# A change to a kernel

A Trainium2 kernel in raw Bass. Each change is traced through the code before it is run; then its result is given, and at the end why.

## The inputs

From the reference program:

~~~python
kernel_name = 'mk_decoder_preln_d1_seqx_r8_2d7449'
~~~

The reference program's inputs, by name, type and shape:

~~~text
x: float32 [2, 256, 512]
ctx_4096: float32 [2, 512, 512]
L0_attn_norm_w: float32 [512]
L0_attn_in_proj_w: float32 [18560, 512]
L0_attn_conv_w: float32 [10240, 4]
L0_attn_conv_b: float32 [10240]
L0_attn_dt_bias: float32 [128]
L0_attn_A_log: float32 [128]
L0_attn_Dp: float32 [128]
L0_attn_gnorm_w: float32 [8192]
L0_attn_out_proj_w: float32 [512, 8192]
L0_xattn_x1_scale: float32 [1]
L0_xattn_x1_zp: float32 [1]
L0_xattn_x2_scale: float32 [1]
L0_xattn_x2_zp: float32 [1]
L0_ffn_W_up: float32 [512, 512]
L0_ffn_gate_w: float32 [4, 512]
L0_ffn_expert_bias: float32 [4]
L0_ffn_lora_A: float32 [4, 8, 512]
L0_ffn_lora_B: float32 [4, 512, 8]
~~~

## The kernel

This version passes the check below. Parts that the changes do not touch are left out, as marked.

~~~python
from contextlib import ExitStack
import numpy as np
import concourse.bass as bass
from concourse import mybir
P = 128
D_MODEL = 512
KT = D_MODEL // P
TOK = 512
BLK = TOK // P
SEQS, SEQ = 2, 256
GROUPS = 8
PAIRS = 8
# ... lines 13 to 19 left out
HALF = PAIRS // 2
# ... lines 21 to 23 left out
EPS = 1e-5
MASKED = -1e30
EXPERTS, RANK = 4, 8
LORA = EXPERTS * RANK
# ... lines 28 to 35 left out
CREDIT = 2
O_CREDIT = 2 * BLK
A_CREDIT = BLK
def decoder_program(nc, x, w_in, conv_tab, d_tab, gn_tab, nw_tab, dtb_tab, alog_tab, w_out, ctx_in,
# ... lines 40 to 43 left out
    with ExitStack() as stack:
        def sem(name):
            return stack.enter_context(nc.semaphore(name))
# ... lines 47 to 49 left out
        def put(name, shape, dt, at=None):
            size = int(np.prod(shape[1:])) * (2 if dt == BF16 else 4)
            where = top[0] if at is None else at[0]
            t = nc.alloc_sbuf_tensor_at(name, shape, dt, offset=where)
            place[name] = where
            if at is None:
                top[0] = where + (size + 31) // 32 * 32
            else:
                at[0] = where + (size + 31) // 32 * 32
            return t
        acc = put("acc", [P, BLK, D_MODEL], F32)
        ident = put("ident", [P, P], F32)
        ident_bf = put("ident_bf", [P, P], BF16)
        mask_bf = put("mask_bf", [P, BLK, P], BF16)
        ones_f = put("ones_f", [P, 2], F32)
        half_f = put("half_f", [P, BLK], F32)
# ... lines 66 to 80 left out
        rstd_g = put("rstd_g", [P, BLK], F32)
        stats = put("stats", [P, BLK, 6], F32)
        mv = put("mv", [P, BLK, 2], F32)
        var_e = put("var_e", [P, BLK], F32)
        rstd_t = put("rstd_t", [P, BLK], F32)
# ... lines 86 to 104 left out
        o_part = put("o_part", [P, BLK, D_MODEL], F32)
# ... lines 106 to 114 left out
        y_hi = put("y_hi", [P, PAIRS, TOK], F32R)
        y_lo = put("y_lo", [P, PAIRS, TOK], F32R)
        wo_hi = put("wo_hi", [P, PAIRS, D_MODEL], F32R)
        wo_lo = put("wo_lo", [P, PAIRS, D_MODEL], F32R)
        assert top[0] <= nc.sbuf_usable_end, (top[0], nc.sbuf_usable_end)
        at = [place["y_hi"]]
# ... lines 121 to 143 left out
        both = put("both", [P, BLK], F32, at)
        assert at[0] <= top[0]
        at = [place["h_hi"]]
        ctx_raw = put("ctx_raw", [P, SEQS, KT, D_MODEL], F32, at)
        lvl2 = put("lvl2", [P, SEQS, KT, D_MODEL], BF16, at)
        wup = put("wup", [P, KT, D_MODEL], F32, at)
        wz = put("wz", [P, KT, LORA + EXPERTS], F32, at)
        ones_bf = put("ones_bf", [P, P], BF16, at)
        inv = put("inv", [P, 2], F32, at)
        shift = put("shift", [P, 2], F32, at)
        s12 = put("s12", [P, 4], F32, at)
        rsum = put("rsum", [P, BLK], F32, at)
        assert at[0] <= place["y_hi"]
        at = [place["hid"]]
        n_t = put("n_t", [P, BLK, D_MODEL], F32, at)
        assert at[0] <= place["b_t"]
        at = [place["decay"]]
# ... lines 161 to 177 stand in the diff
        n_lo = put("n_lo", [P, KT, TOK], F32R, at)
        assert at[0] <= top[0]
        ps_p = [stack.enter_context(nc.psum_tensor(f"ps_p{i}", [P, TOK], F32)) for i in range(2)]
        ps_a = stack.enter_context(nc.psum_tensor("ps_a", [P, 2, TOK], F32))
        ps_t = stack.enter_context(nc.psum_tensor("ps_t", [P, TOK], F32))
# ... lines 183 to 190 stand in the diff
        w_in_s = [sem(f"w_in{i}") for i in range(WRING)]
        wo_in_s = [sem(f"wo_in{i}") for i in range(2)]
        rows_out = sem("rows_out")
        rows_in = [sem(f"rows_in{i}") for i in range(2)]
        ctx_in = [sem(f"ctx_in{s}") for s in range(SEQS)]
        ffn_in = sem("ffn_in")
# ... lines 197 to 231 left out
        y_lo_made = sem("y_lo_made")
# ... lines 233 to 237 left out
        wo_lo_made = sem("wo_lo_made")
        ss_summed = sem("ss_summed")
        ss_kept = sem("ss_kept")
        rstd_made = sem("rstd_made")
        o_made = sem("o_made")
        o_kept = sem("o_kept")
        o_added = sem("o_added")
        vec_chain = sem("vec_chain")
        scales_set = sem("scales_set")
        lvl2_made = sem("lvl2_made")
        var_set = sem("var_set")
        rstd_set = sem("rstd_set")
        lvl1_made = sem("lvl1_made")
        lvl1_turned = sem("lvl1_turned")
        lvl1_kept = sem("lvl1_kept")
        col_summed = sem("col_summed")
        col_kept = sem("col_kept")
        row_summed = sem("row_summed")
        rows_kept = sem("rows_kept")
        x_made = sem("x_made")
        n_made = sem("n_made")
        n_turned = sem("n_turned")
        affine_made = sem("affine_made")
        shift_set = sem("shift_set")
        n_hi_made = sem("n_hi_made")
# ... lines 263 to 269 stand in the diff
        f_made = sem("f_made")
        out_made = sem("out_made")
        def past(eng, s, count):
            if isinstance(count, int) and count < 1:
                return
            eng.wait_ge(s, count)
        def following(g, u, by):
            return (g + (u + by) // PAIRS, (u + by) % PAIRS)
        def exists(last, u, by):
            return not last or u + by < PAIRS
        def run_steps(eng, step):
            for u in range(HALF):
                step(0, u, False, True)
            with eng.Fori(0, GROUPS - 1) as g:
                for u in range(HALF, PAIRS):
                    step(g, u, False, False)
                for u in range(HALF):
# ... lines 287 to 297 left out
        def turn_bank(k):
            return ps_t if k % 2 == 0 else ps_y
        def turn_bank_bf(k):
            return turn_bank(k)[:, 0:TOK // 2].bitcast(BF16)
# ... lines 302 to 305 left out
        last_group = GROUPS - 1
# ... lines 307 to 309 left out
        def _(sp):
# ... lines 311 to 326 left out
            for b in range(BLK):
                sp.dma_start(xt[:, b], x_blocks[:, b]).then_inc(x_in[b], 16)
            sp.dma_start(wdt_raw[:], w_in[TILES * GROUPS]).then_inc(wdt_in, 16)
            for dst, src in ((nw, nw_tab), (dtb, dtb_tab), (alog, alog_tab), (conv_all, conv_tab)):
                sp.dma_start(dst[:], src).then_inc(tabs_in, 16)
            for t in range(WRING):
                load_w(0, t)
            for dst, src in ((d_all, d_tab), (gn_all, gn_tab)):
                sp.dma_start(dst[:], src).then_inc(tabs_in, 16)
            sp.dma_start(cst[:], consts.to_broadcast([P, 8])).then_inc(tabs_in, 16)
            for t in range(WRING, 2 + 2 * LEAD + WRING):
                load_w(0, t)
            sp.wait_ge(vec_pre, V_ACS_SPLIT)
# ... lines 340 to 342 left out
            sp.wait_ge(rows_out, 32)
# ... lines 344 to 349 left out
            def step(g, u, last, first):
# ... lines 351 to 354 left out
                if exists(last, u, 2):
                    load_wo(*following(g, u, 2))
                if exists(last, u, LEAD):
                    load_w(*weights_ahead(g, u, 1))
                    if u == 5 and not last or u == 6:
# ... lines 360 to 364 left out
            run_steps(sp, step)
            sp.wait_ge(proj_made, TILES * GROUPS)
            sp.wait_ge(w_lo_made, TILES * GROUPS + 2)
            for s_w in range(WRING):
                sp.wait_ge(w_in_s[s_w], 16 * ((TILES * GROUPS + 4 - s_w) // WRING + 1))
            for b in range(SEQS):
                sp.dma_start(ctx_raw[:, b], ctx_tiles[:, b]).then_inc(ctx_in[b], 16)
# ... lines 372 to 378 stand in the diff
            sp.wait_ge(stored, 16 * BLK)
        @block.gpsimd
        def _(pool):
            nc.gpsimd.memset(half_f[:], -0.5).then_inc(pool_pre, 1)
            for i, ap in enumerate((ident, ident_bf, mask_bf)):
                nc.gpsimd.memset(ap[:], 0.0).then_inc(pool_pre, 1)
# ... lines 385 to 387 left out
            for ap in (ident, ident_bf):
# ... lines 389 to 393 left out
            pool.sem_inc(cdec_made, CREDIT)
            pool.sem_inc(y_lo_made, CREDIT)
            pool.wait_ge(vec_pre, V_VAR)
            nc.gpsimd.tensor_tensor(rstd_t[:], var_e[:], half_f[:], ALU.pow).then_inc(pool_pre, 1)
            pool.wait_ge(vec_pre, V_MS)
            nc.gpsimd.tensor_tensor(rms[:], ms_e[:], half_f[:], ALU.pow).then_inc(pool_pre, 1)
# ... lines 400 to 403 left out
            def c_decayed(g, u):
# ... lines 405 to 407 left out
                pool.wait_ge(y_made, CREDIT + PAIRS * g + u - 1)
                for h in range(2):
                    ins = nc.gpsimd.tensor_tensor(c_dec[:, u % 2, h], eacs[:, u % 2, h], c_cur[:], ALU.mult)
                ins.then_inc(cdec_made, 1)
            def low_part(g, u):
                pool.wait_ge(y_hi_made, PAIRS * g + u + 1)
                pool.wait_ge(o_made, free_slot(g, u))
                nc.gpsimd.tensor_tensor(y_lo[:, u, :], yg[:, u % 2, :], y_hi[:, u, :].bitcast(F32),
                                        ALU.subtract).then_inc(y_lo_made, 1)
            def norm(g):
                pool.wait_ge(ss_kept, g + 1)
                pool.wait_ge(o_added, A_CREDIT + 2 * BLK * g)
                nc.gpsimd.tensor_tensor(rstd_g[:], ss_g[:], half_f[:], ALU.pow).then_inc(rstd_made, 1)
            c_decayed(0, 0)
            def step(g, u, last, first):
                if exists(last, u, 1):
                    c_decayed(*following(g, u, 1))
                low_part(g, u)
                if u == 0 and not first:
# ... lines 427 to 441 stand in the diff
            act.sem_inc(prev_made, CREDIT)
            act.wait_ge(wdt_in, 16)
            nc.scalar.activation(wdt_hi[:], wdt_raw[:], ACT.Copy).then_inc(act_pre, 1)
            def hi_part(p, t):
                act.wait_ge(w_in_s[t % WRING], 96 * p + 16 * (t // WRING + 1))
                past(act, proj_made, TILES * p + t - WRING + 1)
                nc.scalar.activation(w_hi[:, t % WRING, :], w_raw[:, t % WRING, :],
                                     ACT.Copy).then_inc(w_hi_made, 1)
            act.wait_ge(pool_pre, G_CONST + 2)
            for b in range(BLK):
                act.wait_ge(vec_pre, V_ACC + b)
                nc.scalar.activation(hs[:, b, :], acc[:, b, :], ACT.Copy, scale=rms[:, b:b + 1]
# ... lines 454 to 464 left out
            nc.scalar.activation(dt_abs[:], ps_x[:], ACT.Abs, bias=dtb[:, 0:1]).then_inc(act_pre, 1)
# ... lines 466 to 483 left out
            def exp_rows(g, u):
                act.wait_ge(acs_spread, PAIRS * g + u + 1)
                act.wait_ge(cdec_made, CREDIT + PAIRS * g + u - 1)
# ... lines 487 to 489 left out
            def exp_decay(g, u):
# ... lines 491 to 493 left out
                act.wait_ge(y_made, CREDIT + PAIRS * g + u - 1)
# ... lines 495 to 500 left out
            def keep_state(g, u):
                act.wait_ge(state_made, CREDIT + PAIRS * g + u + 1)
                act.wait_ge(y_made, CREDIT + PAIRS * g + u - 1)
                nc.scalar.copy(prev[:, u % 2], ps_x[:, 0:2 * P].rearrange("n (b c) -> n b c", b=SEQS)
                               ).then_inc(prev_made, 1)
            def high_and_square(g, u):
                act.wait_ge(yg_made, PAIRS * g + u + 1)
                act.wait_ge(o_made, free_slot(g, u))
                nc.scalar.activation(y_hi[:, u, :], yg[:, u % 2, :], ACT.Copy).then_inc(y_hi_made, 1)
                act.wait_ge(ysum_made, CREDIT + PAIRS * g + u - 1)
                nc.scalar.activation(ysq[:, u % 2, :], yg[:, u % 2, :], ACT.Square).then_inc(ysq_made, 1)
            def hi_part_out(g, u):
# ... lines 513 to 515 left out
                act.wait_ge(o_made, free_slot(g, u))
                nc.scalar.activation(wo_hi[:, u, :], wo_raw[:, u % 2, :], ACT.Copy,
                                     scale=gn_g[:, u:u + 1]).then_inc(wo_hi_made, 1)
            def keep_bc(g):
# ... lines 520 to 524 left out
                act.wait_ge(cdec_made, CREDIT + PAIRS * g)
                nc.scalar.copy(c_cur[:], c_t[:].rearrange("n (b c i) -> n b c i", b=SEQS, c=2)[:, :, 1, :]
                               ).then_inc(c_copied, 1)
            def keep_half(g, b):
                act.wait_ge(o_made, O_CREDIT + 2 * BLK * g + b + 1)
                nc.scalar.copy(o_part[:, b, :], ps_o[:]).then_inc(o_kept, 1)
# ... lines 531 to 557 left out
            def step(g, u, last, first):
# ... lines 559 to 584 left out
                if u >= HALF:
                    keep_half(g, u - HALF)
                if near:
                    keep_state(*nxt)
                if ahead:
                    tanh_gate(p, v)
                if u == 5 and not last:
                    hi_part(g + 1, 2)
# ... lines 593 to 621 stand in the diff
            pe.sem_inc(state_made, CREDIT)
            pe.sem_inc(o_made, O_CREDIT)
            pe.sem_inc(ss_summed, 1)
            def three(bank, stat_hi, stat_lo, mov_hi, mov_lo, first, last):
                nc.tensor.matmul(bank, stat_hi, mov_hi, start=first, stop=False)
                nc.tensor.matmul(bank, stat_lo, mov_hi, start=False, stop=False)
                return nc.tensor.matmul(bank, stat_hi, mov_lo, start=False, stop=last)
            pe.wait_ge(pool_pre, G_CONST)
            for k in range(KT):
                for b in range(BLK):
                    if k == 0:
                        pe.wait_ge(act_pre, A_HS + b)
                    ins = nc.tensor.transpose(h_banks[k][:, b * P:(b + 1) * P],
                                              hs[:, b, k * P:(k + 1) * P], ident[:])
# ... lines 636 to 676 left out
            def spread(g, u):
                pe.wait_ge(rows_in[u % 2], 32 * HALF * g + 32 * (u // 2 + 1))
# ... lines 679 to 690 left out
            def states(g, u):
# ... lines 692 to 695 left out
                else:
                    pe.wait_ge(prev_made, CREDIT + PAIRS * g + u)
# ... lines 698 to 703 left out
            def scan(g, u):
                pe.wait_ge(m_made, PAIRS * g + u + 1)
                pe.wait_ge(hc_made, PAIRS * g + u + 1)
                pe.wait_ge(prev_made, CREDIT + PAIRS * g + u + 1)
                pe.wait_ge(cdec_made, CREDIT + PAIRS * g + u + 1)
# ... lines 709 to 735 left out
            def sum_squares(g):
                pe.wait_ge(ysum_made, CREDIT + PAIRS * g + PAIRS)
                if not (isinstance(g, int) and g == last_group):
                    pe.wait_ge(prev_made, CREDIT + PAIRS * g + PAIRS + 1)
                for b in range(BLK):
                    ins = nc.tensor.matmul(ps_x[:, b:b + 1], ysum[:, b * P:(b + 1) * P], ones_f[:, 0:1],
                                           start=True, stop=True)
                ins.then_inc(ss_summed, 1)
            def out_half(g, half, b):
                if b == 0:
                    pe.wait_ge(y_lo_made, CREDIT + PAIRS * g + HALF * (half + 1))
                    pe.wait_ge(wo_lo_made, CREDIT + PAIRS * g + HALF * (half + 1))
                if half == 0 and b == 0:
                    pe.wait_ge(o_added, A_CREDIT + 2 * BLK * g)
                elif half == 0 or b == 0:
                    pe.wait_ge(o_kept, BLK * g + (b if half == 0 else BLK))
                else:
                    pe.wait_ge(o_added, A_CREDIT + 2 * BLK * g + 2 * b - 1)
# ... lines 754 to 757 left out
                ins.then_inc(o_made, 1)
            def last_half(b, pairs):
                t = slice(b * P, (b + 1) * P)
                for u in pairs:
                    ins = three(tail_banks[b][:], y_hi[:, u, t], y_lo[:, u, t], wo_hi[:, u, :],
                                wo_lo[:, u, :], u == HALF, u == PAIRS - 1)
                return ins
# ... lines 765 to 787 left out
            def step(g, u, last, first):
# ... lines 789 to 809 left out
                if u >= HALF:
                    out_half(g, 0, u - HALF)
                elif not first:
                    out_half(g - 1, 1, u)
                if near:
                    states(*nxt)
                if ahead:
                    project(p, gate_tile(v))
# ... lines 818 to 908 stand in the diff
            def mark(ins):
                ins.then_inc(vec_pre, 1)
                pre[0] += 1
                return pre[0]
            dve.sem_inc(wo_lo_made, CREDIT)
            dve.sem_inc(ysum_made, CREDIT)
            dve.sem_inc(o_added, A_CREDIT)
# ... lines 916 to 918 left out
            for b in range(BLK):
                dve.wait_ge(vec_pre, b + 1)
                mark(nc.vector.bn_aggr(mv[:, b, :], stats[:, b, :]))
            dve.wait_ge(vec_pre, pre[0])
            n = mark(nc.vector.tensor_scalar_add(var_e[:], mv[:, :, 1], EPS))
# ... lines 924 to 948 left out
            def lo_part(p, t):
                dve.wait_ge(w_hi_made, TILES * p + t + 1)
                s = t % WRING
                nc.vector.tensor_tensor(w_lo[:, s, :], w_raw[:, s, :], w_hi[:, s, :].bitcast(F32),
                                        ALU.subtract).then_inc(w_lo_made, 1)
# ... lines 954 to 963 left out
            def conv(p, t):
# ... lines 965 to 968 left out
                for j in range(1, TAPS):
# ... lines 970 to 972 left out
                    nc.vector.scalar_tensor_tensor(
                        out=dst, in0=src[:, :, 0:SEQ - j], scalar=conv_g[:, i, TAPS - 1 - j:TAPS - j],
                        in1=dst, op0=ALU.mult, op1=ALU.add).then_inc(conved, 1)
            def silu(p, t):
# ... lines 977 to 981 left out
                nc.vector.scalar_tensor_tensor(
                    out=dst, in0=th[:, i % 2, :], scalar=1.0, in1=cacc[:, i % 2].rearrange("c b t -> c (b t)"),
                    op0=ALU.add, op1=ALU.mult).then_inc(silu_made, 1)
            def silu_gate(p, u):
                dve.wait_ge(gate_tanh, PAIRS * p + u + 1)
                nc.vector.scalar_tensor_tensor(out=gate[:, u % RING, :], in0=thg[:], scalar=1.0,
                                               in1=bank_of(p, gate_tile(u))[:], op0=ALU.add,
                                               op1=ALU.mult).then_inc(gate_made, 1)
            def tokens_hid(g, u):
                dve.wait_ge(hid_turned, PAIRS * g + u + 1)
                dve.wait_ge(y_made, CREDIT + PAIRS * g + u - 1)
# ... lines 993 to 998 left out
                dve.wait_ge(state_made, CREDIT + PAIRS * g + u - 1)
# ... lines 1000 to 1003 left out
            def mix(g, u):
# ... lines 1005 to 1008 left out
                nc.vector.tensor_tensor(m, m, cb[:].rearrange("j b i -> j (b i)").unsqueeze(1).to_broadcast(
                    [P, 2, TOK]), ALU.mult).then_inc(m_made, 1)
            def gated(g, u):
                dve.wait_ge(y_made, CREDIT + PAIRS * g + u + 1)
                nc.vector.scalar_tensor_tensor(out=y1[:], in0=hid[:, u % RING, :], scalar=d_g[:, u:u + 1],
                                               in1=ps_y[:], op0=ALU.mult, op1=ALU.add).then_inc(y1_made, 1)
                dve.wait_ge(y1_made, PAIRS * g + u + 1)
                dve.wait_ge(ysq_made, CREDIT + PAIRS * g + u - 1)
                dve.wait_ge(y_lo_made, CREDIT + PAIRS * g + u - 1)
                nc.vector.tensor_tensor(yg[:, u % 2, :], y1[:], gate[:, u % RING, :],
                                        ALU.mult).then_inc(yg_made, 1)
            def add_squares(g, u):
                dve.wait_ge(ysq_made, CREDIT + PAIRS * g + u + 1)
# ... lines 1022 to 1024 left out
                else:
                    dve.wait_ge(ysum_made, CREDIT + PAIRS * g + u)
                    ins = nc.vector.tensor_tensor(ysum[:], ysum[:], ysq[:, u % 2, :], ALU.add)
                ins.then_inc(ysum_made, 1)
            def lo_part_out(g, u):
                dve.wait_ge(wo_hi_made, PAIRS * g + u + 1)
                nc.vector.scalar_tensor_tensor(
                    out=wo_lo[:, u, :], in0=wo_raw[:, u % 2, :], scalar=gn_g[:, u:u + 1],
                    in1=wo_hi[:, u, :].bitcast(F32), op0=ALU.mult, op1=ALU.subtract
                ).then_inc(wo_lo_made, 1)
            def keep_squares(g):
# ... lines 1036 to 1046 stand in the diff
                    out=acc[:, b, :], in0=o_part[:, b, :], scalar=rstd_g[:, b:b + 1],
                    in1=acc[:, b, :], op0=ALU.mult, op1=ALU.add).then_inc(o_added, 1)
            def keep_cb(g):
                dve.wait_ge(cb_made, g + 1)
                nc.vector.tensor_copy(cb[:].rearrange("j b i -> j (b i)"), ps_x[:]).then_inc(cb_kept, 1)
            def head_tables(g):
# ... lines 1053 to 1057 left out
            def out_tables(g):
                past(dve, y1_made, PAIRS * g)
                dve.wait_ge(wo_lo_made, CREDIT + PAIRS * g)
# ... lines 1061 to 1130 left out
            def step(g, u, last, first):
# ... lines 1132 to 1157 left out
                if u == 6 and not last:
# ... lines 1159 to 1166 left out
                if ahead:
                    conv(p, hid_tile(v))
                add_squares(g, u)
                if ahead:
                    lo_part(p, hid_tile(v) + 3)
                if u < HALF and not first:
# ... lines 1173 to 1180 stand in the diff
                done[0] += 1
            def chain():
                dve.wait_ge(vec_chain, done[0])
            def context_levels(s):
                if s == 0:
                    scales()
                dve.wait_ge(ctx_in[s], 16)
                v = ctx_raw[:, s]
                note(nc.vector.tensor_scalar(v, v, inv[:, 1:2], cst[:, 3:4], ALU.mult, ALU.add))
                chain()
                note(nc.vector.tensor_scalar(v, v, 0.0, 255.0, ALU.max, ALU.min))
                chain()
                nc.vector.tensor_scalar(lvl2[:, s], v, ROUND, -(ROUND + MID), ALU.add, ALU.add
                                        ).then_inc(lvl2_made, 1)
            def scales():
                dve.wait_ge(proj_made, TILES * GROUPS)
                dve.wait_ge(w_lo_made, TILES * GROUPS + 2)
                dve.wait_ge(w_in_s[(TILES * GROUPS + 4) % WRING], 16 * ((TILES * GROUPS + 4) // WRING + 1))
                dve.wait_ge(w_in_s[(TILES * GROUPS + 3) % WRING], 16 * ((TILES * GROUPS + 3) // WRING + 1))
                dve.wait_ge(w_in_s[(TILES * GROUPS + 2) % WRING], 16 * ((TILES * GROUPS + 2) // WRING + 1))
                note(nc.vector.memset(ones_bf[:], 1.0))
                note(nc.vector.reciprocal(inv[:, 0:1], cst[:, 0:1]))
                note(nc.vector.reciprocal(inv[:, 1:2], cst[:, 2:3]))
                note(nc.vector.tensor_scalar(shift[:, 0:1], cst[:, 1:2], -1.0, MID, ALU.mult, ALU.add))
                note(nc.vector.tensor_scalar(shift[:, 1:2], cst[:, 3:4], -1.0, MID, ALU.mult, ALU.add))
                note(nc.vector.tensor_tensor(s12[:, 0:1], cst[:, 0:1], cst[:, 2:3], ALU.mult))
                chain()
                note(nc.vector.tensor_tensor(s12[:, 1:2], s12[:, 0:1], shift[:, 0:1], ALU.mult))
                note(nc.vector.tensor_tensor(s12[:, 2:3], s12[:, 0:1], shift[:, 1:2], ALU.mult))
                chain()
                note(nc.vector.scalar_tensor_tensor(out=s12[:, 3:4], in0=s12[:, 1:2], scalar=float(D_MODEL),
                                                    in1=shift[:, 1:2], op0=ALU.mult, op1=ALU.mult))
                chain()
            def shift_mean(s):
                b = slice(2 * s, 2 * s + 2)
                dve.wait_ge(rstd_set, SEQS + s + 1)
                nc.vector.scalar_tensor_tensor(out=mshift[:, b], in0=mv[:, b, 0], scalar=-1.0,
                                               in1=rstd_t[:, b], op0=ALU.mult, op1=ALU.mult
# ... lines 1219 to 1250 stand in the diff
                chain()
# ... lines 1252 to 1288 stand in the diff
                [P, BLK, EXPERTS]), ALU.add))
            chain()
            note(nc.vector.tensor_reduce(lmax[:], logits, AX_X, ALU.max))
            chain()
            note(nc.vector.tensor_tensor(hit[:], logits, lmax[:].unsqueeze(2).to_broadcast(
                [P, BLK, EXPERTS]), ALU.is_equal))
            chain()
            note(nc.vector.tensor_scalar(none_yet[:], hit[:], -1.0, 1.0, ALU.mult, ALU.add))
            chain()
            for e in range(1, EXPERTS):
                note(nc.vector.tensor_tensor(hit[:, :, e:], hit[:, :, e:],
# ... lines 1300 to 1311 stand in the diff
                nc.vector.tensor_tensor(acc[:, b, :], acc[:, b, :], tail_banks[b][:], ALU.add
                                        ).then_inc(out_made, 1)
G_CONST = 9
G_RES = G_CONST + 2 + BLK
A_WDT = 1
A_HS = A_WDT + 1
# ... lines 1318 to 1386 left out
~~~

## The check

Each version is built for the chip and then run in the instruction-level simulator with its race detector on. The run must end, and the outputs must be finite and agree with the reference within bounds. A version can fail by a data race, a semaphore race, a deadlock, NaN or inf, wrong values, a read of memory that it has not written, or a refusal by the build. The simulator fills memory that was never written with NaN and refuses most reads of bytes that still belong to an earlier tile.

## Change 1, to the kernel above

~~~diff
--- before.py
+++ after.py
@@ -161,17 +161,20 @@
         lvl1 = put("lvl1", [P, BLK, D_MODEL], BF16, at)
         lvl1_t = put("lvl1_t", [P, KT, TOK], BF16, at)
         col = put("col", [P, SEQS, D_MODEL], F32, at)
-        lb = put("lb", [LORA, D_MODEL], F32, at)
-        zm_t = put("zm_t", [LORA, BLK, P], F32, at)
+        lb = put("lb", [3 * LORA, D_MODEL], F32, at)
+        lb_s = put("lb_s", [3 * LORA, D_MODEL], F32R, at)
+        z_t = put("z_t", [LORA + EXPERTS, TOK], F32, at)
         zl = put("zl", [P, BLK, LORA + EXPERTS], F32, at)
         lmax = put("lmax", [P, BLK], F32, at)
         hit = put("hit", [P, BLK, EXPERTS], F32, at)
         none_yet = put("none_yet", [P, BLK, EXPERTS], F32, at)
-        zm = put("zm", [P, BLK, LORA], F32, at)
+        zm = put("zm", [P, BLK, 3, LORA], F32, at)
+        zm_r = put("zm_r", [P, BLK, LORA], F32R, at)
         assert at[0] <= place["y1"]
         at = [place["y_hi"]]
         wup_hi = put("wup_hi", [P, KT, D_MODEL], F32R, at)
         wup_lo = put("wup_lo", [P, KT, D_MODEL], F32R, at)
+        zm_t = put("zm_t", [3 * LORA, BLK, P], F32R, at)
         wz_hi = put("wz_hi", [P, KT, LORA + EXPERTS], F32R, at)
         wz_lo = put("wz_lo", [P, KT, LORA + EXPERTS], F32R, at)
         n_hi = put("n_hi", [P, KT, TOK], F32R, at)
@@ -183,8 +186,10 @@
         ps_y = stack.enter_context(nc.psum_tensor("ps_y", [P, TOK], F32))
         ps_o = stack.enter_context(nc.psum_tensor("ps_o", [P, TOK], F32))
         ps_x = stack.enter_context(nc.psum_tensor("ps_x", [P, TOK], F32))
-        tail_banks = [ps_o, ps_a[:, 0, :], ps_a[:, 1, :], ps_p[0]]
-        sum_banks = [ps_p[1], ps_t]
+        tail_banks = [ps_a[:, 0, :], ps_a[:, 1, :], ps_p[0], ps_o]
+        sum_banks = [ps_p[1], ps_x]
+        lvl_banks = [ps_t[:, :].bitcast(BF16), ps_y[:, :].bitcast(BF16)]
+        n_banks = [ps_t, ps_y, ps_p[1], ps_x]
         x_in = [sem(f"x_in{b}") for b in range(BLK)]
         tabs_in = sem("tabs_in")
         wdt_in = sem("wdt_in")
@@ -263,7 +268,10 @@
         n_lo_made = sem("n_lo_made")
         f_hi_made = sem("f_hi_made")
         f_lo_made = sem("f_lo_made")
+        lb_split = sem("lb_split")
         z_made = sem("z_made")
+        zt_kept = sem("zt_kept")
+        z_turned = sem("z_turned")
         zm_made = sem("zm_made")
         zm_turned = sem("zm_turned")
         zmt_kept = sem("zmt_kept")
@@ -372,7 +380,8 @@
             sp.dma_start(wup[:], w_up).then_inc(ffn_in, 16)
             sp.dma_start(wz[:], w_z).then_inc(ffn_in, 16)
             sp.wait_ge(y_made, CREDIT + PAIRS * GROUPS)
-            sp.dma_start(lb[:], lora_b).then_inc(ffn_in, 16)
+            for i in range(3):
+                sp.dma_start(lb[i * LORA:(i + 1) * LORA, :], lora_b).then_inc(ffn_in, 16)
             for b in range(BLK):
                 sp.wait_ge(out_made, b + 1)
                 sp.dma_start(out_blocks[:, b], acc[:, b, :]).then_inc(stored, 16)
@@ -427,15 +436,19 @@
                     norm(g - 1)
             run_steps(pool, step)
             norm(last_group)
+            def inverse_deviation(i):
+                b = slice(2 * (i % SEQS), 2 * (i % SEQS) + 2)
+                pool.wait_ge(var_set, i + 1)
+                nc.gpsimd.tensor_tensor(rstd_t[:, b], var_e[:, b], half_f[:, 0:2],
+                                        ALU.pow).then_inc(rstd_set, 1)
+            for i in range(SEQS):
+                inverse_deviation(i)
             for i, (raw, hi, lo) in enumerate(((wz, wz_hi, wz_lo), (wup, wup_hi, wup_lo))):
                 pool.wait_ge(f_hi_made, i + 1)
                 nc.gpsimd.tensor_tensor(lo[:], raw[:], hi[:].bitcast(F32), ALU.subtract
                                         ).then_inc(f_lo_made, 1)
-            for i in range(2 * SEQS):
-                s = slice(2 * (i % SEQS), 2 * (i % SEQS) + 2)
-                pool.wait_ge(var_set, i + 1)
-                nc.gpsimd.tensor_tensor(rstd_t[:, s], var_e[:, s], half_f[:, 0:2],
-                                        ALU.pow).then_inc(rstd_set, 1)
+            for i in range(SEQS, 2 * SEQS):
+                inverse_deviation(i)
         @block.scalar
         def _(act):
             act.sem_inc(ysq_made, CREDIT)
@@ -593,29 +606,34 @@
                     act.wait_ge(conv_tab_set, g + 2)
                     tap(g + 1, 0)
             run_steps(act, step)
-            act.wait_ge(ffn_in, 48)
+            act.wait_ge(ffn_in, 80)
             act.wait_ge(o_made, O_CREDIT + 2 * BLK * GROUPS)
             for raw, hi in ((wz, wz_hi), (wup, wup_hi)):
                 nc.scalar.activation(hi[:].rearrange("d k o -> d (k o)"), raw[:].rearrange("d k o -> d (k o)"),
                                      ACT.Copy).then_inc(f_hi_made, 1)
+            nc.scalar.activation(lb_s[:], lb[:], ACT.Copy).then_inc(f_hi_made, 1)
             for b in range(BLK):
                 act.wait_ge(n_made, b + 1)
                 nc.scalar.activation(n_t[:, b, :], n_t[:, b, :], ACT.Identity, scale=inv[:, 0:1],
                                      bias=cst[:, 1:2]).then_inc(affine_made, 1)
-            for s in range(SEQS):
-                for k in range(KT):
-                    act.wait_ge(lvl1_turned, KT * s + k + 1)
-                    nc.scalar.copy(lvl1_t[:, k, 2 * s * P:2 * (s + 1) * P],
-                                   turn_bank_bf(k)[:, 0:2 * P]).then_inc(lvl1_kept, 1)
-            for s in range(SEQS):
-                act.wait_ge(shift_set, s + 1)
-                for b in (2 * s, 2 * s + 1):
+            for i in range(2 * SEQS):
+                q, j = divmod(i, 2)
+                act.wait_ge(lvl1_turned, i + 1)
+                nc.scalar.copy(lvl1_t[:, 2 * j:2 * j + 2, 2 * q * P:2 * (q + 1) * P],
+                               lvl_banks[q][:, j * TOK:(j + 1) * TOK].rearrange("d (k t) -> d k t", k=2)
+                               ).then_inc(lvl1_kept, 1)
+            for q in range(SEQS):
+                act.wait_ge(shift_set, q + 1)
+                for b in (2 * q, 2 * q + 1):
                     nc.scalar.activation(n_t[:, b, :], acc[:, b, :], ACT.Identity, scale=rstd_t[:, b:b + 1],
                                          bias=mshift[:, b:b + 1]).then_inc(n_made, 1)
-                for k in range(KT):
-                    act.wait_ge(n_turned, KT * s + k + 1)
-                    nc.scalar.activation(n_hi[:, k, 2 * s * P:2 * (s + 1) * P], turn_bank(k)[:, 0:2 * P],
+                for j in range(2):
+                    act.wait_ge(n_turned, 2 * q + j + 1)
+                    nc.scalar.activation(n_hi[:, 2 * j:2 * j + 2, 2 * q * P:2 * (q + 1) * P],
+                                         n_banks[2 * q + j][:].rearrange("d (k t) -> d k t", k=2),
                                          ACT.Copy).then_inc(n_hi_made, 1)
+            act.wait_ge(z_made, 1)
+            nc.scalar.copy(z_t[:], ps_t[0:LORA + EXPERTS, :]).then_inc(zt_kept, 1)
         @block.tensor
         def _(pe):
             pe.sem_inc(y_made, CREDIT)
@@ -818,91 +836,95 @@
                 if u == 5 and not last:
                     project(g + 1, 0)
             run_steps(pe, step)
-            for b in range(BLK):
-                if b == 0:
-                    pe.wait_ge(y_lo_made, CREDIT + PAIRS * GROUPS - 1)
-                    pe.wait_ge(wo_lo_made, CREDIT + PAIRS * GROUPS - 1)
-                    pe.wait_ge(o_kept, BLK * GROUPS)
-                if b == 2:
-                    sum_squares(last_group)
-                last_half(b, range(HALF, PAIRS - 1))
+            sum_squares(last_group)
             pe.wait_ge(y_lo_made, CREDIT + PAIRS * GROUPS)
             pe.wait_ge(wo_lo_made, CREDIT + PAIRS * GROUPS)
             for b in range(BLK):
-                last_half(b, (PAIRS - 1,)).then_inc(o_made, 1)
-            for s in range(SEQS):
-                pe.wait_ge(lvl2_made, s + 1)
+                if b == BLK - 1:
+                    pe.wait_ge(o_kept, BLK * GROUPS)
+                t = slice(b * P, (b + 1) * P)
+                for u in range(HALF, PAIRS):
+                    ins = three(tail_banks[b][:], y_hi[:, u, t], y_lo[:, u, t], wo_hi[:, u, :],
+                                wo_lo[:, u, :], u == HALF, u == PAIRS - 1)
+                ins.then_inc(o_made, 1)
+            for q in range(SEQS):
+                pe.wait_ge(lvl2_made, q + 1)
+                if q == 1:
+                    pe.wait_ge(ss_kept, GROUPS)
                 for k in range(KT):
-                    ins = nc.tensor.matmul(sum_banks[s][:], ones_bf[:], lvl2[:, s, k, :], start=(k == 0),
+                    ins = nc.tensor.matmul(sum_banks[q][:], ones_bf[:], lvl2[:, q, k, :], start=(k == 0),
                                            stop=(k == KT - 1))
                 ins.then_inc(col_summed, 1)
-            for s in range(SEQS):
-                for k in range(KT):
-                    past(pe, lvl1_kept, KT * s + k - 1)
-                    if s == 0 and k == 0:
-                        pe.wait_ge(col_kept, SEQS)
-                    for b in (2 * s, 2 * s + 1):
-                        if k == 0:
-                            pe.wait_ge(lvl1_made, b + 1)
-                        ins = nc.tensor.transpose(turn_bank_bf(k)[:, b % 2 * P:(b % 2 + 1) * P],
-                                                  lvl1[:, b, k * P:(k + 1) * P], ident_bf[:])
+            for q in range(SEQS):
+                for j in range(2):
+                    for k in (2 * j, 2 * j + 1):
+                        for b in (0, 1):
+                            pe.wait_ge(lvl1_made, 2 * q + b + 1)
+                            c = (2 * k + b) * P
+                            ins = nc.tensor.transpose(lvl_banks[q][:, c:c + P],
+                                                      lvl1[:, 2 * q + b, k * P:(k + 1) * P], ident_bf[:])
                     ins.then_inc(lvl1_turned, 1)
-            for s in range(SEQS):
-                pe.wait_ge(lvl1_kept, KT * (s + 1))
-                if s == 0:
-                    pe.wait_ge(o_added, A_CREDIT + 2 * BLK * GROUPS)
-                for b in (2 * s, 2 * s + 1):
+            pe.wait_ge(col_kept, SEQS)
+            for q in range(SEQS):
+                pe.wait_ge(lvl1_kept, 2 * (q + 1))
+                for b in (2 * q, 2 * q + 1):
                     for k in range(KT):
                         ins = nc.tensor.matmul(ps_x[:, b:b + 1], lvl1_t[:, k, b * P:(b + 1) * P],
                                                ones_bf[:, 0:1], start=(k == 0), stop=(k == KT - 1))
-                ins.then_inc(row_summed, 1)
-                for b in (2 * s, 2 * s + 1):
-                    for k in range(KT):
-                        ins = nc.tensor.matmul(tail_banks[b][:], lvl1_t[:, k, b * P:(b + 1) * P],
-                                               lvl2[:, s, k, :], start=(k == 0), stop=(k == KT - 1))
-                    ins.then_inc(x_made, 1)
-                if s == 0:
-                    pe.wait_ge(rows_kept, 1)
+            ins.then_inc(row_summed, 1)
+            pe.wait_ge(o_added, A_CREDIT + 2 * BLK * GROUPS)
+            for b in range(BLK):
+                for k in range(KT):
+                    ins = nc.tensor.matmul(tail_banks[b][:], lvl1_t[:, k, b * P:(b + 1) * P],
+                                           lvl2[:, b // 2, k, :], start=(k == 0), stop=(k == KT - 1))
+                ins.then_inc(x_made, 1)
             nz = LORA + EXPERTS
-            def forward(bank, b, w_h, w_l, last):
+            def forward(b):
                 t = slice(b * P, (b + 1) * P)
                 for k in range(KT):
-                    ins = three(bank, n_hi[:, k, t], n_lo[:, k, t], w_h[:, k, :], w_l[:, k, :], k == 0,
-                                last and k == KT - 1)
-                return ins
+                    three(tail_banks[b][:], n_hi[:, k, t], n_lo[:, k, t], wup_hi[:, k, :], wup_lo[:, k, :],
+                          k == 0, False)
             def add_lora(b):
-                nc.tensor.matmul(tail_banks[b][:], zm_t[:, b, :], lb[:], start=False,
+                nc.tensor.matmul(tail_banks[b][:], zm_t[:, b, :], lb_s[:], start=False,
                                  stop=True).then_inc(f_made, 1)
-            for s in range(SEQS):
-                blocks = (2 * s, 2 * s + 1)
+            pe.wait_ge(rows_kept, 1)
+            for q in range(SEQS):
+                for j in range(2):
+                    for k in (0, 1):
+                        for b in (0, 1):
+                            pe.wait_ge(n_made, BLK + 2 * q + b + 1)
+                            c = (2 * k + b) * P
+                            ins = nc.tensor.transpose(
+                                n_banks[2 * q + j][:, c:c + P],
+                                n_t[:, 2 * q + b, (2 * j + k) * P:(2 * j + k + 1) * P], ident[:])
+                    ins.then_inc(n_turned, 1)
+            pe.wait_ge(f_lo_made, 1)
+            for q in range(SEQS):
+                pe.wait_ge(n_lo_made, 2 * (q + 1))
+                t = slice(2 * q * P, 2 * (q + 1) * P)
                 for k in range(KT):
-                    past(pe, n_lo_made, KT * s + k - 1)
-                    for b in blocks:
-                        if k == 0:
-                            pe.wait_ge(n_made, BLK + b + 1)
-                        ins = nc.tensor.transpose(turn_bank(k)[:, b % 2 * P:(b % 2 + 1) * P],
-                                                  n_t[:, b, k * P:(k + 1) * P], ident[:])
-                    ins.then_inc(n_turned, 1)
-                if s == 0:
-                    pe.wait_ge(rows_kept, 2)
-                    pe.wait_ge(f_lo_made, 1)
-                pe.wait_ge(n_lo_made, KT * (s + 1))
-                for b in blocks:
-                    ins = forward(ps_x[:, b * nz:(b + 1) * nz], b, wz_hi, wz_lo, True)
+                    ins = three(ps_t[0:nz, t], wz_hi[:, k, :], wz_lo[:, k, :], n_hi[:, k, t], n_lo[:, k, t],
+                                k == 0, k == KT - 1)
             ins.then_inc(z_made, 1)
             pe.wait_ge(f_lo_made, 2)
-            for b in (0, 1):
-                forward(tail_banks[b][:], b, wup_hi, wup_lo, False)
+            forward(0)
+            pe.wait_ge(zt_kept, 1)
+            for b in range(BLK):
+                ins = nc.tensor.transpose(ps_y[:, b * nz:(b + 1) * nz], z_t[:, b * P:(b + 1) * P],
+                                          ident[0:nz, 0:nz])
+            ins.then_inc(z_turned, 1)
+            forward(1)
+            forward(2)
             pe.wait_ge(zm_made, 1)
             for b in range(BLK):
-                ins = nc.tensor.transpose(ps_p[1][0:LORA, b * P:(b + 1) * P], zm[:, b, :], ident[:])
+                ins = nc.tensor.transpose(ps_p[1][0:3 * LORA, b * P:(b + 1) * P],
+                                          zm[:, b].rearrange("t i z -> t (i z)"), ident[:])
             ins.then_inc(zm_turned, 1)
-            forward(tail_banks[2][:], 2, wup_hi, wup_lo, False)
+            forward(3)
             pe.wait_ge(zmt_kept, 1)
-            for b in (0, 1, 2):
+            pe.wait_ge(lb_split, 1)
+            for b in range(BLK):
                 add_lora(b)
-            forward(tail_banks[3][:], 3, wup_hi, wup_lo, False)
-            add_lora(3)
         @block.vector
         def _(dve):
             pre = [0]
@@ -1036,11 +1058,11 @@
                 dve.wait_ge(ss_summed, g + 2)
                 nc.vector.tensor_scalar(ss_g[:], ps_x[:, 0:BLK], 1.0 / (PAIRS * P), 4 * EPS, ALU.mult,
                                         ALU.add).then_inc(ss_kept, 1)
-            def add_out(g, b, bank=ps_o):
+            def add_out(g, b):
                 if b == 0:
                     dve.wait_ge(rstd_made, g + 1)
                 dve.wait_ge(o_made, O_CREDIT + 2 * BLK * g + BLK + b + 1)
-                nc.vector.tensor_tensor(o_part[:, b, :], bank[:], o_part[:, b, :], ALU.add
+                nc.vector.tensor_tensor(o_part[:, b, :], ps_o[:], o_part[:, b, :], ALU.add
                                         ).then_inc(o_added, 1)
                 dve.wait_ge(o_added, A_CREDIT + 2 * BLK * g + 2 * b + 1)
                 nc.vector.scalar_tensor_tensor(
@@ -1173,8 +1195,6 @@
                     add_out(g - 1, u)
                 if u == 5 and not last:
                     conv_table(g + 1)
-                if last and u >= 6:
-                    context_levels(u - 6)
             done = [0]
             def note(ins):
                 ins.then_inc(vec_chain, 1)
@@ -1219,32 +1239,45 @@
                                                ).then_inc(shift_set, 1)
             run_steps(dve, step)
             keep_squares(last_group)
-            def variances(s):
-                pair = (2 * s, 2 * s + 1)
+            context_levels(0)
+            def variances(q):
+                pair = (2 * q, 2 * q + 1)
                 for b in pair:
                     note(nc.vector.bn_stats(stats[:, b, :], acc[:, b, :]))
                 chain()
                 for b in pair:
                     note(nc.vector.bn_aggr(mv[:, b, :], stats[:, b, :]))
                 chain()
-                nc.vector.tensor_scalar_add(var_e[:, 2 * s:2 * s + 2], mv[:, 2 * s:2 * s + 2, 1], EPS
+                nc.vector.tensor_scalar_add(var_e[:, 2 * q:2 * q + 2], mv[:, 2 * q:2 * q + 2, 1], EPS
                                             ).then_inc(var_set, 1)
-            for s in range(SEQS):
-                pair = (2 * s, 2 * s + 1)
-                for b in pair:
-                    add_out(last_group, b, tail_banks[b])
-                dve.wait_ge(o_added, A_CREDIT + 2 * BLK * last_group + 2 * pair[1] + 2)
-                variances(s)
-            for s in range(SEQS):
-                dve.wait_ge(col_summed, s + 1)
-                nc.vector.tensor_scalar(col[:, s, :], sum_banks[s][:], s12[:, 1:2], s12[:, 3:4],
-                                        ALU.mult, ALU.add).then_inc(col_kept, 1)
-                for b in (2 * s, 2 * s + 1):
-                    dve.wait_ge(rstd_set, s + 1)
+            dve.wait_ge(rstd_made, GROUPS)
+            dve.wait_ge(o_kept, BLK * GROUPS)
+            for b in range(BLK):
+                nc.vector.scalar_tensor_tensor(out=acc[:, b, :], in0=o_part[:, b, :],
+                                               scalar=rstd_g[:, b:b + 1], in1=acc[:, b, :], op0=ALU.mult,
+                                               op1=ALU.add).then_inc(o_added, 1)
+            for q in range(SEQS):
+                for b in (2 * q, 2 * q + 1):
+                    dve.wait_ge(o_made, O_CREDIT + 2 * BLK * last_group + BLK + b + 1)
+                    dve.wait_ge(o_added, A_CREDIT + 2 * BLK * last_group + b + 1)
+                    nc.vector.scalar_tensor_tensor(out=acc[:, b, :], in0=tail_banks[b][:],
+                                                   scalar=rstd_g[:, b:b + 1], in1=acc[:, b, :], op0=ALU.mult,
+                                                   op1=ALU.add).then_inc(o_added, 1)
+                dve.wait_ge(o_added, A_CREDIT + 2 * BLK * last_group + BLK + 2 * q + 2)
+                variances(q)
+            def normalised(q):
+                dve.wait_ge(rstd_set, q + 1)
+                for b in (2 * q, 2 * q + 1):
                     nc.vector.tensor_scalar(n_t[:, b, :], acc[:, b, :], mv[:, b, 0:1], rstd_t[:, b:b + 1],
                                             ALU.subtract, ALU.mult).then_inc(n_made, 1)
-            for s in range(SEQS):
-                pair = (2 * s, 2 * s + 1)
+            def column_sums(q):
+                dve.wait_ge(col_summed, q + 1)
+                nc.vector.tensor_scalar(col[:, q, :], sum_banks[q][:], s12[:, 1:2], s12[:, 3:4],
+                                        ALU.mult, ALU.add).then_inc(col_kept, 1)
+            normalised(0)
+            normalised(1)
+            for q in range(SEQS):
+                pair = (2 * q, 2 * q + 1)
                 for b in pair:
                     dve.wait_ge(affine_made, b + 1)
                     note(nc.vector.tensor_scalar(n_t[:, b, :], n_t[:, b, :], 0.0, 255.0, ALU.max, ALU.min))
@@ -1252,37 +1285,44 @@
                 for b in pair:
                     nc.vector.tensor_scalar(lvl1[:, b, :], n_t[:, b, :], ROUND, -(ROUND + MID), ALU.add,
                                             ALU.add).then_inc(lvl1_made, 1)
-            for s in range(SEQS):
-                pair = (2 * s, 2 * s + 1)
-                dve.wait_ge(row_summed, s + 1)
-                nc.vector.tensor_scalar(rsum[:, 2 * s:2 * s + 2], ps_x[:, 2 * s:2 * s + 2], s12[:, 2:3], None,
-                                        ALU.mult).then_inc(rows_kept, 1)
-                dve.wait_ge(rows_kept, s + 1)
-                dve.wait_ge(col_kept, s + 1)
-                for b in pair:
-                    note(nc.vector.scalar_tensor_tensor(out=acc[:, b, :], in0=col[:, s, :],
-                                                        scalar=rsum[:, b:b + 1], in1=acc[:, b, :],
-                                                        op0=ALU.add, op1=ALU.add))
-                chain()
-                for b in pair:
+            column_sums(0)
+            context_levels(1)
+            column_sums(1)
+            dve.wait_ge(row_summed, 1)
+            nc.vector.tensor_scalar(rsum[:], ps_x[:, 0:BLK], s12[:, 2:3], None, ALU.mult
+                                    ).then_inc(rows_kept, 1)
+            dve.wait_ge(rows_kept, 1)
+            dve.wait_ge(col_kept, SEQS)
+            for b in range(BLK):
+                note(nc.vector.scalar_tensor_tensor(out=acc[:, b, :], in0=col[:, b // 2, :],
+                                                    scalar=rsum[:, b:b + 1], in1=acc[:, b, :],
+                                                    op0=ALU.add, op1=ALU.add))
+            chain()
+            for q in range(SEQS):
+                for b in (2 * q, 2 * q + 1):
                     dve.wait_ge(x_made, b + 1)
                     note(nc.vector.scalar_tensor_tensor(out=acc[:, b, :], in0=tail_banks[b][:],
                                                         scalar=s12[:, 0:1], in1=acc[:, b, :],
                                                         op0=ALU.mult, op1=ALU.add))
                 chain()
-                variances(s)
-                if s == 0:
+                variances(q)
+                if q == 0:
+                    low = slice(2 * LORA, 3 * LORA)
+                    dve.wait_ge(f_hi_made, 3)
+                    nc.vector.tensor_tensor(lb_s[low, :], lb[low, :], lb_s[low, :].bitcast(F32),
+                                            ALU.subtract).then_inc(lb_split, 1)
                     shift_mean(0)
             shift_mean(1)
-            for i in range(SEQS * KT):
-                s, k = divmod(i, KT)
-                t = slice(2 * s * P, 2 * (s + 1) * P)
+            for i in range(2 * SEQS):
+                q, j = divmod(i, 2)
                 dve.wait_ge(n_hi_made, i + 1)
-                nc.vector.tensor_tensor(n_lo[:, k, t], turn_bank(k)[:, 0:2 * P], n_hi[:, k, t].bitcast(F32),
-                                        ALU.subtract).then_inc(n_lo_made, 1)
+                part = n_hi[:, 2 * j:2 * j + 2, 2 * q * P:2 * (q + 1) * P]
+                nc.vector.tensor_tensor(n_lo[:, 2 * j:2 * j + 2, 2 * q * P:2 * (q + 1) * P],
+                                        n_banks[i][:].rearrange("d (k t) -> d k t", k=2),
+                                        part.bitcast(F32), ALU.subtract).then_inc(n_lo_made, 1)
             nz = LORA + EXPERTS
-            dve.wait_ge(z_made, 1)
-            note(nc.vector.tensor_copy(zl[:].rearrange("t b z -> t (b z)"), ps_x[:, 0:BLK * nz]))
+            dve.wait_ge(z_turned, 1)
+            note(nc.vector.tensor_copy(zl[:].rearrange("t b z -> t (b z)"), ps_y[:, 0:BLK * nz]))
             chain()
             logits = zl[:, :, LORA:nz]
             note(nc.vector.tensor_tensor(logits, logits, cst[:, 4:8].unsqueeze(1).to_broadcast(
@@ -1300,12 +1340,19 @@
                                              none_yet[:, :, e - 1:e].to_broadcast([P, BLK, EXPERTS - e]),
                                              ALU.mult))
                 chain()
-            nc.vector.tensor_tensor(
-                zm[:].rearrange("t b (e r) -> t b e r", e=EXPERTS),
+            note(nc.vector.tensor_tensor(
+                zm[:, :, 2, :].rearrange("t b (e r) -> t b e r", e=EXPERTS),
                 zl[:, :, 0:LORA].rearrange("t b (e r) -> t b e r", e=EXPERTS),
-                hit[:].unsqueeze(3).to_broadcast([P, BLK, EXPERTS, RANK]), ALU.mult).then_inc(zm_made, 1)
+                hit[:].unsqueeze(3).to_broadcast([P, BLK, EXPERTS, RANK]), ALU.mult))
+            chain()
+            note(nc.vector.tensor_copy(zm_r[:], zm[:, :, 2, :]))
+            chain()
+            note(nc.vector.tensor_tensor(zm[:, :, 1, :], zm[:, :, 2, :], zm_r[:].bitcast(F32), ALU.subtract))
+            note(nc.vector.tensor_copy(zm[:, :, 0, :], zm_r[:].bitcast(F32)))
+            chain()
+            nc.vector.tensor_copy(zm[:, :, 2, :], zm_r[:].bitcast(F32)).then_inc(zm_made, 1)
             dve.wait_ge(zm_turned, 1)
-            nc.vector.tensor_copy(zm_t[:].rearrange("z b t -> z (b t)"), ps_p[1][0:LORA, :]
+            nc.vector.tensor_copy(zm_t[:].rearrange("z b t -> z (b t)"), ps_p[1][0:3 * LORA, :]
                                   ).then_inc(zmt_kept, 1)
             for b in range(BLK):
                 dve.wait_ge(f_made, b + 1)
~~~

### Trace

**Step 1. Inventory, in diff order.**
- Buffers: `lb` grows to 96 partitions. `lb_s`, `z_t` and `zm_r` are new, and `zm` gains a factor 3. `zm_t` moves to the `y_hi` overlay as [96, 4, 128] F32R.
- Banks: `tail_banks` = a0, a1, p0, o. `sum_banks` = p1, x. `lvl_banks` = bf16 views of `ps_t`, `ps_y`. `n_banks` = t, y, p1, x.
- New semaphores: `lb_split`, `zt_kept`, `z_turned`.
- SP: three `lb` DMAs, so `ffn_in` reaches 80.
- Pool: the first two `inverse_deviation` calls come before the weight splits.
- ACT: `lb_s` copy, two-k level copies, two-k `n_hi` copies, `z_t` copy.
- PE: tail, column sums, transposes, row sums, products, z, LoRA.
- DVE: `context_levels` leaves `step`. Residual add, row sums, `n_lo`, `lb_s` low rows and the zm split are changed.

**Step 2. Space.** The `y_hi` overlay holds 8192 + 8192 + 2048 + 576 + 576 + 8192 + 8192 = 35968 bytes, against 65536 for the four arrays beneath. The `decay` overlay grows by 3584 bytes. Its limit `place["y1"]` depends on lines left out, so that total cannot be formed.

**Step 3. `ffn_in`.** `wup` and `wz` give 32 and three `lb` copies give 48, so 80 matches `act.wait_ge(ffn_in, 80)`. The `lb` copies keep the old wait `y_made >= CREDIT + 64`, and `lb` keeps its offset. No other printed wait uses an intermediate count.

**Step 4. Tail banks.** Is each free when PE starts? `y_lo_made` at CREDIT + 64 follows the last `yg`, which needs the last scan and gate. Hence a0, a1 and p0 have been read. `ps_o` is b = 3, behind `o_kept >= 32`, the full count of 4 per group over 8 groups. `sum_squares(7)` keeps its own waits, and `ss_summed` becomes 9, which `keep_squares(7)` awaits.

**Step 5. `o_added`.** After group 6 it is 4 + 56 = 60. Pool's `norm(7)` waits for 60 and DVE waits for `rstd_made` 8. The four first-half adds give 61 to 64. The second-half add for b waits for 61 + b, so its own `acc` block has landed. Four more give 68, and `variances` waits for 66 and 68. PE's wait for 68 is reachable. The removed `add_out` pair computed (o1 + o2)·rstd + acc, and the two adds compute the same sum.

**Step 6. Possible cycle over `context_levels(1)`.** PE does column sum 0, then needs `lvl2_made >= 2`. DVE reaches that after `normalised`, the `lvl1` writes and `column_sums(0)`, which needs only `col_summed` 1. The `lvl1` writes need ACT's affine, which needs `f_hi_made` work gated by `o_made` 72, already posted by the PE tail. Pool now serves `rstd_set` 1 and 2 before waiting for `f_hi_made`. No cycle. `ps_x` for column sum 1 is behind `ss_kept >= 8`.

**Step 7. Level transposes.** The bf16 view has 1024 columns, all within one 2 KiB bank. PE runs:
`c = (2 * k + b) * P`, `nc.tensor.transpose(lvl_banks[q][:, c:c + P], ...)`, and after each j `ins.then_inc(lvl1_turned, 1)`.
- q=0, j=0: k=0,1 write columns 0 to 511 of `ps_t`, and `lvl1_turned` becomes 1.
- q=0, j=1: k=2,3 write columns 512 to 1023 of the same `ps_t`. The only wait is `lvl1_made >= 1` and 2, already met.
- q=1 does the same in `ps_y`.

ACT for i=0 does `act.wait_ge(lvl1_turned, 1)` and then copies `lvl_banks[0][:, 0:512]`. Can that read meet the j=1 writes? The bytes are disjoint, 0 to 1023 against 1024 to 2047. The Trainium skill's PSUM page says, though, that TensorE writing and ScalarE reading one bank × quadrant at once raise a collision even at disjoint columns, and that guarding goes by bank.

Does any line order them? The removed `past(pe, lvl1_kept, KT * s + k - 1)` made PE wait before reusing a bank, with k alternating between two banks. The new loop has no `lvl1_kept` wait. PE's first is `pe.wait_ge(lvl1_kept, 2 * (q + 1))`, after all sixteen transposes. ACT's i=0 copy waits for count 1, not 2. Neither direction is ordered. PE is free to issue j=1 immediately, just as ACT starts its copy, so overlap is also the likely timing. The same happens at i=2 in `ps_y`. All 128 partitions are involved, so every quadrant meets.

**Step 8. `n` transposes, the sister loop.** Each `(q, j)` has its own bank of t, y, p1, x, with four 128-column fp32 tiles filling it before the increment. Entry is behind `rows_kept` 1 (`ps_x`), `col_kept` 2 (p1) and `lvl1_kept` 4 (t, y). No shared bank there.

**Step 9. Row sums and products.** `ps_x` is rewritten after `col_kept` 2, with one `row_summed` after all four columns, so DVE reads only after PE finishes. Products enter `tail_banks` after `o_added` 68.

**Step 10. z path.** z for q=0 writes `ps_t` after `n_lo_made` 2, so ACT and DVE have finished with banks t and y. The q=1 `start` clears bits, not q=0's finished data. ACT copies after `z_made`. Transposes into `ps_y` have a [36, 128] input with a 36-square identity. Closed.

**Step 11. LoRA numerics.** `zm` rows are hi, lo, hi and `lb_s` rows are hi, hi, lo, so one K = 96 product gives hi·hi + lo·hi + hi·lo. `lb_s` rows 64 to 95 are rewritten after `f_hi_made` 3, and PE waits for `lb_split`. `chain()` separates reading and overwriting `zm[:, :, 2, :]`. `zm_t` is behind `zmt_kept`.

**Step 12. Weighing.** Counts, values and waits elsewhere close. The unordered PE write and ACT read in `ps_t`, then `ps_y`, remains. It is the first fault met, and a race detector that counts PSUM bank conflicts should report it. The residual doubts are whether that detector works by bank here, and the unseen `y1` limit. The forecast is a data race on the PSUM bank.

Verdict before the run: it fails with a data race (chance of passing: 14 in 100).

### Result

The version failed with a data race.

~~~text
PsumBankConflict: PSUM bank conflict (core 0): Activation READ(ps_t) and the earlier PE WRITE(ps_t) both use PSUM bank 4, partitions 0-31, and nothing orders them: the earlier instruction is PE instruction #4038 and engine Activation is only synchronized with PE instructions through #4034.
Prior Instruction I-3263 :  PE Matmult wait:S[lvl1_made]>=2 out=[dt.bfloat16@ps_t_set+896:[[1024, 128], [1, 128]]] in=[dt.bfloat16@ident_bf_51_set:[[128, 128], [1, 128]], dt.bfloat16@lvl1_142_set+896:[[2048, 128], [1, 128]]] start_tensor_calc=True stop_tensor_calc=True is_transpose=True tile_size=(128, 128) tile_position=(0, 0)  update:S[lvl1_turned]++1
Current Instruction I-1716 : ACT TensorCopy wait:S[lvl1_turned]>=1 out=[dt.bfloat16@lvl1_t_143_set:[[2048, 128], [512, 2], [1, 256]]] in=[dt.bfloat16@ps_t_set:[[1024, 128], [1, 512]]]  update:S[lvl1_kept]++1
~~~

## Trying a fix

Step 7 found this. The reader is ACT I-1716, waiting for `lvl1_turned` >= 1 on `ps_t`; the writer is PE I-3263 (#4038), the last j=1 transpose, at column 896. ACT is synchronized only through #4034. `ps_y` at i=2 has the same slip, so both need the pair's full count.

~~~diff
--- before.py
+++ after.py
@@ -619,5 +619,5 @@
             for i in range(2 * SEQS):
                 q, j = divmod(i, 2)
-                act.wait_ge(lvl1_turned, i + 1)
+                act.wait_ge(lvl1_turned, 2 * (q + 1))
                 nc.scalar.copy(lvl1_t[:, 2 * j:2 * j + 2, 2 * q * P:2 * (q + 1) * P],
                                lvl_banks[q][:, j * TOK:(j + 1) * TOK].rearrange("d (k t) -> d k t", k=2)
~~~

ACT now waits for 2 before either `ps_t` copy and for 4 before either `ps_y` copy, so each bank is complete when read. PE reaches 4 without any `lvl1_kept` wait, so no cycle arises, and it rewrites these banks only after `lvl1_kept` 4. No space or total count changes. The later bank uses recount as ordered; the remaining risk is a second fault hidden by the first, or the unseen `y1` layout. Chance of passing: 85 in 100.

The patched version passed the check.

The pass confirms that full counts of 2 and 4 order both pairs of copies after their banks' transposes, without a cycle. The patch cures the fault; the patched version was not run on a chip. It gives up any overlap of the j=0 copy with the j=1 transposes, which one bank does not allow anyway. With ACT's old count of `i + 1`, a wait in PE for `lvl1_kept` >= 2q + 1 before the j=1 transposes would also order them; that was not run, and beside the patched ACT wait it would be a cycle. The risk named in the unseen `y1` layout did not show.

## Why change 1 failed

The rule is in the Trainium skill's PSUM page: TensorE writing while ScalarE reads one bank × quadrant collides even at disjoint columns. Before the change, `turn_bank(k)` alternated two banks and `past(pe, lvl1_kept, KT * s + k - 1)` held back each reuse of a bank by the level transposes.

On a chip. The page measured wrong read data and status 1004 on trn2, so a chip would be harmed whenever the two overlap; this kernel was not run there.

The trace in hindsight. The forecast was right, and by the true cause. Step 7 decided it, with the two column ranges of `ps_t`, the early release of ACT and the removed wait. The recounted figures hold: 35968 and 3584 bytes, `ffn_in` 80, `o_added` 60 to 68, `o_made` 72. Step 4's claim that a0, a1 and p0 "have been read" rested partly on left-out lines. The result settles both doubts of Step 12: whether the detector works by bank, and the `y1` limit, since the version got past `assert at[0] <= place["y1"]` and was run. The repeat that Step 7 expected at i=2 in `ps_y` is not in the message; the patched version orders that copy too.

To carry over. When transposes are regrouped so that the same quadrants of a PSUM bank are filled in two parts with a semaphore increment after each, and another engine reads them, check that the reader waits for both parts, or that PE waits for the reader of the first part before writing the second, even though the columns are disjoint.
